# A change to a kernel

A Trainium2 kernel in Tile for eight cores. Each change is traced through the code before it is run; then its result is given, and at the end why.

## The inputs

From the reference program:

~~~python
kernel_name = 'mk_seq_postln_d1_jaxref_r4_31288a'
~~~

The reference program's inputs, by name, type and shape, before any split over the cores:

~~~text
L0_attn_x: bfloat16 [2, 2048, 256]
L0_attn_Wq: bfloat16 [256, 256]
L0_attn_Wk: bfloat16 [256, 256]
L0_attn_Wv: bfloat16 [256, 256]
L0_attn_Wo: bfloat16 [256, 256]
L0_attn_Wqp: bfloat16 [256, 256]
L0_attn_Wkp: bfloat16 [256, 256]
L0_attn_lambda_raw: bfloat16 [16]
L0_ffn_W1: bfloat16 [8, 256, 512]
L0_ffn_b1: bfloat16 [8, 512]
L0_ffn_W3: bfloat16 [8, 256, 512]
L0_ffn_b3: bfloat16 [8, 512]
L0_ffn_W2: bfloat16 [8, 512, 256]
L0_ffn_b2: bfloat16 [8, 256]
L0_ffn_Wg: bfloat16 [256, 8]
L0_ffn_bg: bfloat16 [8]
L0_ffn_Wf: bfloat16 [256, 256]
L0_ffn_bf: bfloat16 [256]
~~~

## The kernel

This version passes the check below.

~~~python
import math
import concourse.bass as bass
import concourse.tile as tile
from concourse import mybir
FP32 = mybir.dt.float32
BF16 = mybir.dt.bfloat16
I32 = mybir.dt.int32
ACT = mybir.ActivationFunctionType
ALU = mybir.AluOpType
AX = mybir.AxisListType
N_CORES = 8
S = 2048
D = 256
NH = 4
NE = 8
HID = 512
SHIFT = 22.0
HEADROOM = 66.0
L_MIN = 1.0e-26
FP16 = mybir.dt.float16
I16 = mybir.dt.int16
AMP_EPS = 1e-6
LN_EPS = 1e-5
GROUPS = [list(range(8))]
LAST = [0]
BLOCKS = [(0, 512), (512, 512), (1024, 512), (1536, 512)]
def input_shard_spec():
    col = (None, ("core_b", "hbm"))
    return {
        "L0_attn_Wq": col,
        "L0_attn_Wk": col,
        "L0_attn_Wv": col,
        "L0_attn_Wqp": col,
        "L0_attn_Wkp": col,
        "L0_attn_lambda_raw": (("core_b", "hbm"),),
    }
MAGIC = 1597463007.0
ONES = 1.0 + 0x3F80 / 2.0**23
def rsqrt_newton(nc, pool, out, var, mul, eps, n, tag):
    v = pool.tile([128, n], FP32, tag="nv" + tag, name="nv" + tag)
    vh = pool.tile([128, n], FP32, tag="nh" + tag, name="nh" + tag)
    y = pool.tile([128, n], FP32, tag="ny" + tag, name="ny" + tag)
    a = pool.tile([128, n], FP32, tag="na" + tag, name="na" + tag)
    nc.vector.tensor_scalar(v[:], var, mul, eps, op0=ALU.mult, op1=ALU.add)
    nc.vector.tensor_scalar(y[:].bitcast(I32), v[:].bitcast(I32), -0.5, MAGIC, op0=ALU.mult, op1=ALU.add)
    nc.vector.tensor_scalar(vh[:], v[:], -0.5, None, op0=ALU.mult)
    for it in range(2):
        dst = out if it == 1 else y[:]
        nc.vector.tensor_tensor(a[:], y[:], y[:], ALU.mult)
        nc.vector.tensor_tensor(a[:], a[:], vh[:], ALU.mult)
        nc.vector.scalar_tensor_tensor(dst, a[:], 1.5, y[:], op0=ALU.add, op1=ALU.mult)
def ln_stats(nc, pool, x, eng, T):
    st = pool.tile([128, 6], FP32, tag="ln_st", name="ln_st")[0:T]
    mv = pool.tile([128, 2], FP32, tag="ln_mv", name="ln_mv")[0:T]
    v = pool.tile([128, 1], FP32, tag="ln_v", name="ln_v")[0:T]
    vh = pool.tile([128, 1], FP32, tag="ln_vh", name="ln_vh")[0:T]
    y = pool.tile([128, 3], FP32, tag="ln_y", name="ln_y")[0:T]
    nc.vector.bn_stats(st, x)
    nc.vector.bn_aggr(mv, st)
    eng.tensor_scalar(v, mv[:, 1:2], LN_EPS, None, op0=ALU.add)
    eng.tensor_scalar(y[:, 0:1].bitcast(I32), v.bitcast(I32), -0.5, MAGIC, op0=ALU.mult, op1=ALU.add)
    eng.tensor_scalar(vh, v, -0.5, None, op0=ALU.mult)
    for i in range(2):
        a = pool.tile([128, 1], FP32, tag=f"ln_a{i}", name="ln_a")[0:T]
        eng.tensor_scalar(a, y[:, i : i + 1], y[:, i : i + 1], vh, op0=ALU.mult, op1=ALU.mult)
        eng.tensor_scalar(y[:, i + 1 : i + 2], a, 1.5, y[:, i : i + 1], op0=ALU.add, op1=ALU.mult)
    return mv[:, 0:1], y[:, 2:3]
def ln_stats_act(nc, pool, x, eps, T):
    st = pool.tile([128, 6], FP32, tag="ln_st", name="ln_st")[0:T]
    mv = pool.tile([128, 2], FP32, tag="ln_mv", name="ln_mv")[0:T]
    sd = pool.tile([128, 1], FP32, tag="ln_v", name="ln_sd")[0:T]
    rs = pool.tile([128, 1], FP32, tag="ln_vh", name="ln_rs")[0:T]
    nc.vector.bn_stats(st, x)
    nc.vector.bn_aggr(mv, st)
    nc.scalar.activation(sd, mv[:, 1:2], ACT.Sqrt, bias=eps[0:T])
    nc.vector.reciprocal(rs, sd)
    return mv[:, 0:1], rs
def kernel(tc, ins, outs):
    ET = mybir.EngineType
    with tc.manual_schedule(engines={ET.PE, ET.Activation, ET.DVE, ET.SP, ET.Pool}):
        _body(tc, ins, outs)
def _body(tc, ins, outs):
    nc = tc.nc
    out = outs[0]
    x = ins["L0_attn_x"]
    pid = nc.sync.partition_id()
    bidx = pid // 4
    ctx_pools = []
    def open_pool(cm):
        p = cm.__enter__()
        ctx_pools.append(cm)
        return p
    const = open_pool(tc.sbuf_pool(name="const", bufs=1))
    feat = open_pool(tc.sbuf_pool(name="feat", bufs=1))
    prep = open_pool(tc.sbuf_pool(name="prep", bufs=1))
    wts = open_pool(tc.sbuf_pool(name="wts", bufs=1))
    work = open_pool(tc.sbuf_pool(name="work", bufs=2))
    psS = open_pool(tc.psum_pool(name="psS", bufs=3))
    psR = open_pool(tc.psum_pool(name="psR", bufs=1))
    late, turn = [False], [0]
    def ring2(shape, dt, name):
        turn[0] ^= 1
        return psR.tile(shape, dt, tag="mo"[turn[0]], name=name)
    def ring(shape, dt, name):
        return ring2(shape, dt, name) if late[0] else psS.tile(shape, dt, tag="S", name=name)
    def kview(a, p=128):
        return a[:, :].rearrange("(c p) n -> p c n", p=p)
    ident = const.tile([128, 128], FP32, name="ident")
    identb = const.tile([128, 128], BF16, name="identb")
    nc.gpsimd.memset(ident[:], 1.0)
    nc.gpsimd.affine_select(
        out=ident[:], in_=ident[:], pattern=[[-1, 128]], compare_op=ALU.is_equal,
        fill=0.0, base=0, channel_multiplier=1,
    )
    nc.scalar.preload_act_table(ACT.Softplus)
    xs = feat.tile([128, 16, D], BF16, tag="xs", name="xs")
    xv = x[bass.ds(bidx, 1), :, :].rearrange("o (n p) d -> p (o n) d", p=128)
    for c in range(4):
        nc.sync.dma_start(out=xs[:, 4 * c : 4 * c + 4, :], in_=xv[:, 4 * c : 4 * c + 4, :])
    wqk = const.tile([128, 2, 128], BF16, name="wqk")
    wph = const.tile([128, 2, 128], BF16, name="wph")
    wv = const.tile([128, 2, 64], BF16, name="wv")
    lamb = const.tile([128, 1], BF16, name="lamb")
    nc.scalar.dma_start(out=wqk[:, :, 0:64], in_=kview(ins["L0_attn_Wq"]))
    nc.scalar.dma_start(out=wqk[:, :, 64:128], in_=kview(ins["L0_attn_Wk"]))
    nc.scalar.dma_start(out=wph[:, :, 0:64], in_=kview(ins["L0_attn_Wqp"]))
    nc.scalar.dma_start(out=wph[:, :, 64:128], in_=kview(ins["L0_attn_Wkp"]))
    nc.scalar.dma_start(out=wv[:], in_=kview(ins["L0_attn_Wv"]))
    for h in range(NH):
        src = ins["L0_attn_lambda_raw"][h : h + 1].unsqueeze(0).broadcast_to([16, 1])
        nc.gpsimd.dma_start(out=lamb[16 * h : 16 * h + 16, :], in_=src)
    idle = prep.tile([128, 512], BF16, tag="an", name="idle")
    nc.vector.memset(idle[:], 0.0)
    for _ in range(8):
        nc.tensor.matmul(
            ring2([128, 512], FP32, "warm")[:], lhsT=idle[:, 0:128], rhs=idle[:], start=True, stop=True
        )
    W13 = wts.tile([128, NE, 4, HID], BF16, name="W13")
    Wr = wts.tile([128, NE, HID], BF16, name="Wr")
    W2 = wts.tile([128, NE, 4, D], BF16, name="W2")
    def load13(e):
        nc.sync.dma_start(out=W13[0:64, e], in_=kview(ins["L0_ffn_W1"][e], 64))
        nc.sync.dma_start(out=W13[64:128, e], in_=kview(ins["L0_ffn_W3"][e], 64))
    def load2(e):
        nc.sync.dma_start(out=W2[:, e], in_=kview(ins["L0_ffn_W2"][e]))
    for lo, n in ((0, "L0_ffn_W1"), (64, "L0_ffn_W3")):
        nc.sync.dma_start(
            out=Wr[lo : lo + 64], in_=ins[n][:, 0, :].unsqueeze(0).broadcast_to([64, NE, HID])
        )
    Wo = wts.tile([128, 2, D], BF16, name="Wo")
    Wf = wts.tile([128, 2, D], BF16, name="Wf")
    Wg = wts.tile([128, 2, NE], BF16, name="Wg")
    Wgr = wts.tile([128, NE], BF16, name="Wgr")
    bg = wts.tile([1, NE], BF16, name="bg")
    Wgf = wts.tile([128, 2, NE], FP32, name="Wgf")
    b2T = wts.tile([128, 2, NE], BF16, name="b2T")
    b2f = wts.tile([NE, D], BF16, name="b2f")
    bfb = wts.tile([128, D], BF16, name="bfb")
    XR = wts.tile([128, len(BLOCKS), D], BF16, name="XR")
    nc.sync.dma_start(out=Wo[:], in_=kview(ins["L0_attn_Wo"]))
    nc.sync.dma_start(out=Wg[:], in_=kview(ins["L0_ffn_Wg"]))
    nc.sync.dma_start(out=Wgr[:], in_=ins["L0_ffn_Wg"][0:1, :].broadcast_to([128, NE]))
    nc.sync.dma_start(out=bg[:], in_=ins["L0_ffn_bg"][:].unsqueeze(0))
    nc.sync.dma_start(out=bfb[:], in_=ins["L0_ffn_bf"][:].unsqueeze(0).broadcast_to([128, D]))
    nc.sync.dma_start(out=Wf[:], in_=kview(ins["L0_ffn_Wf"]))
    with nc.allow_non_contiguous_dma("small bias load"):
        for kc in range(2):
            nc.sync.dma_start(
                out=b2T[:, kc, :], in_=ins["L0_ffn_b2"][:, 128 * kc : 128 * kc + 128].rearrange("e p -> p e")
            )
    def load_rows(blocks):
        for I in blocks:
            q0, W = BLOCKS[I]
            n = W // 8
            for b in range(2):
                xr = x[b, q0 : q0 + W, :].rearrange("(k s a) d -> s a k d", s=8, a=16)
                nc.sync.dma_start(
                    out=XR[n * b : n * b + n, I, :],
                    in_=xr[bass.ds(pid, 1)].rearrange("o a k d -> (o a) k d"),
                )
    for e in range(4):
        load13(e)
    load2(0)
    cw = const.tile([1, 2, 64], FP32, name="cw")
    nc.vector.memset(cw[:, 0], -2.04 / 16)
    nc.vector.memset(cw[:, 1], -0.1275 / 16)
    lneps = const.tile([128, 1], FP32, name="lneps")
    nc.vector.memset(lneps[:], LN_EPS)
    halfpi = const.tile([128, 1], FP32, name="halfpi")
    nc.vector.memset(halfpi[:], math.pi / 2)
    scol = const.tile([128, 1], FP32, name="scol")
    nc.vector.memset(scol[0:64, :], 0.25)
    nc.vector.memset(scol[64:128, :], 1.0)
    lcol = const.tile([128, 1], FP32, name="lcol")
    nc.vector.memset(lcol[64:128, :], 1.0)
    nc.vector.tensor_copy(identb[:], ident[:])
    bo = const.tile([128, 8], BF16, name="bo")
    nc.vector.memset(bo[:], 1.0)
    nc.gpsimd.affine_select(
        out=bo[:], in_=bo[:], pattern=[[-16, 8]], compare_op=ALU.is_ge,
        fill=0.0, base=0, channel_multiplier=1,
    )
    nc.gpsimd.affine_select(
        out=bo[:], in_=bo[:], pattern=[[16, 8]], compare_op=ALU.is_ge,
        fill=0.0, base=15, channel_multiplier=-1,
    )
    F = prep.tile([128, 4, S], BF16, tag="F", name="F")
    SelW = prep.tile([128, 16, 8, 16], BF16, name="SelW")
    nc.vector.memset(SelW[:].rearrange("p k g d -> p (k g d)").bitcast(FP32), ONES)
    nc.gpsimd.affine_select(
        out=SelW[:].rearrange("p k g d -> p (k g) d"), in_=SelW[:].rearrange("p k g d -> p (k g) d"),
        pattern=[[-1, 128], [0, 16]], compare_op=ALU.is_equal, fill=0.0, base=0, channel_multiplier=1,
    )
    V1 = feat.tile([128, 16, NH, 32], BF16, name="v1")
    nc.vector.memset(V1[:].rearrange("p n h d -> p (n h d)").bitcast(FP32), 0.0)
    nc.vector.memset(V1[:, :, :, 0:1], 1.0)
    dmask = const.tile([128, 2, 128], BF16, name="dmask")
    nc.vector.memset(dmask[:], 3.0e38)
    nc.gpsimd.affine_select(
        out=dmask[:], in_=dmask[:], pattern=[[0, 2], [1, 128]], compare_op=ALU.is_ge,
        fill=0.0, base=0, channel_multiplier=-1,
    )
    nc.gpsimd.memset(F[64:128, 3, :].bitcast(FP32), ONES)
    def sub(eng, e, k):
        eng.tensor_tensor(
            W13[:, e, 2 * k : 2 * k + 2], W13[:, e, 2 * k : 2 * k + 2],
            Wr[:, e, :].unsqueeze(1).broadcast_to([128, 2, HID]), ALU.subtract,
        )
    QF = [feat.tile([128, S], BF16, name=f"qf{p}") for p in range(2)]
    KF = [feat.tile([128, S], BF16, name=f"kf{p}") for p in range(2)]
    xT = prep.tile([128, 2, S], BF16, tag="xT", name="xT")
    amp = prep.tile([128, S], BF16, tag="amp", name="amp")
    sq = prep.tile([128, S], BF16, tag="sq", name="sq")
    th = prep.tile([128, S], FP16, tag="th", name="th")
    ab = prep.tile([128, S], FP16, tag="ab", name="ab")
    an = prep.tile([128, S], BF16, tag="an", name="an")
    H = [slice(0, 1024), slice(1024, 2048)]
    C = [slice(512 * c, 512 * c + 512) for c in range(4)]
    def proj(dst, w, c):
        for kc in range(2):
            nc.tensor.matmul(dst, lhsT=w[:, kc, :], rhs=xT[:, kc, C[c]], start=(kc == 0), stop=(kc == 1))
    def xpose(c):
        tp = ring2([128, 2, 4, 128], BF16, "tp")
        for kc in range(2):
            for n in range(4):
                nc.tensor.transpose(tp[:, kc, n, :], xs[:, 4 * c + n, 128 * kc : 128 * kc + 128], identb[:])
        nc.vector.tensor_copy(xT[:, :, C[c]].rearrange("p k (n t) -> p k n t", n=4), tp[:])
    pa = [psS.tile([128, 1024], FP32, tag="S", name="pa") for _ in range(2)]
    def proj_a(c):
        proj(pa[c // 2][:, 512 * (c % 2) : 512 * (c % 2) + 512], wqk, c)
    def proj_b(h):
        t = psS.tile([128, 1024], FP32, tag="S", name="pb")
        for c in range(2):
            proj(t[:, 512 * c : 512 * c + 512], wph, 2 * h + c)
        nc.scalar.activation(th[:, H[h]], t[:], ACT.Tanh)
    def inv_rms():
        ss = ring2([128, 128], FP32, "ss")
        for k in range(16):
            nc.tensor.matmul(
                ss[:, 8 * k : 8 * k + 8], lhsT=sq[:, 128 * k : 128 * k + 128], rhs=bo[:], start=True, stop=True
            )
        rs = prep.tile([128, 128], FP32, name="rs")
        rsqrt_newton(nc, prep, rs[:], ss[:], 1.0 / 16.0, AMP_EPS, 128, "amp")
        return rs
    def spread(rs):
        rTp = ring2([128, 128], FP32, "rTp")
        nc.tensor.transpose(rTp[:], rs[:], ident[:])
        rT = prep.tile([128, 128], BF16, name="rT")
        nc.vector.tensor_copy(rT[:], rTp[:])
        return rT
    def norm_amp(c, rT):
        ps = ring2([128, 4, 128], FP32, "ps")
        for k in range(4):
            nc.tensor.matmul(
                ps[:, k, :], lhsT=SelW[:, 4 * c + k].rearrange("p g d -> p (g d)"), rhs=rT[:],
                start=True, stop=True,
            )
        nc.vector.scalar_tensor_tensor(
            an[:, C[c]], amp[:, C[c]], lcol[:, 0:1], ps[:].rearrange("p k t -> p (k t)"),
            op0=ALU.mult, op1=ALU.mult,
        )
    def values(g):
        tv = ring2([128, 8, 64], FP32, "tv")
        for n in range(8):
            for kc in range(2):
                nc.tensor.matmul(
                    tv[:, n, :], lhsT=xT[:, kc, 128 * (8 * g + n) : 128 * (8 * g + n) + 128],
                    rhs=wv[:, kc, :], start=(kc == 0), stop=(kc == 1),
                )
        nc.vector.tensor_copy(V1[:, 8 * g : 8 * g + 8, :, 1:17], tv[:].rearrange("p n (h d) -> p n h d", h=NH))
    def absval(r):
        nc.vector.tensor_scalar(ab[:, r].bitcast(I16), th[:, r].bitcast(I16), 0x7FFF, None, op0=ALU.bitwise_and)
    PI = 3.1415925
    def sincos(r):
        nc.scalar.activation(sn[:, r], th[:, r], ACT.Sin, scale=PI)
        nc.scalar.activation(cs[:, r], ab[:, r], ACT.Sin, scale=-PI, bias=halfpi[:, 0:1])
    def features(r):
        nc.vector.tensor_tensor(F[:, 2, r], sn[:, r], an[:, r], ALU.mult)
        nc.vector.tensor_tensor(F[:, 1, r], cs[:, r], an[:, r], ALU.mult)
        for p in range(2):
            nc.sync.dma_start(out=KF[p][:, r], in_=F[64 + 32 * p : 96 + 32 * p, :, r])
            nc.sync.dma_start(out=QF[p][:, r], in_=F[32 * p : 32 * p + 32, :, r])
    most = const.tile([128, 2, 2], FP32, name="most")
    norms = const.tile([1, 2, 2], FP32, name="norms")
    over = const.tile([64, 2], BF16, name="over")
    def squares(h):
        sq2 = prep.tile([128, S // 2], BF16, tag="sq", name="sq2")
        nc.gpsimd.tensor_tensor(sq2[:], F[:, 0, H[h]], F[:, 0, H[h]], ALU.mult)
        return sq2
    def row_norms(h, sq2):
        s2 = ring2([128, 64], FP32, "s2")
        for k in range(8):
            nc.tensor.matmul(
                s2[:, 8 * k : 8 * k + 8], lhsT=sq2[:, 128 * k : 128 * k + 128], rhs=bo[:], start=True, stop=True
            )
        nc.vector.tensor_reduce(
            most[:, h], s2[:].rearrange("p (k z g) -> p z k g", k=8, z=2), axis=AX.XY, op=ALU.max
        )
        if h:
            nc.vector.tensor_tensor(most[:, 1], most[:, 1], most[:, 0], ALU.max)
        for z in range(2):
            nc.gpsimd.tensor_reduce(norms[:, h, z : z + 1], most[:, h, z : z + 1], axis=AX.C, op=ALU.max)
    def set_shift(h):
        sb = ring2([64, 1], FP32, "sb")
        for z in range(2):
            nc.tensor.matmul(sb[:], lhsT=cw[:, z], rhs=norms[:, h, z : z + 1], start=(z == 0), stop=(z == 1))
        nc.vector.tensor_scalar(
            over[:, h : h + 1], sb[:], (SHIFT + HEADROOM - 2.5) / 16, 0.0, op0=ALU.add, op1=ALU.min
        )
        nc.gpsimd.tensor_copy(F[0:64, 3, H[h]], over[:, h : h + 1].broadcast_to([64, S // 2]))
    xpose(0)
    xpose(1)
    proj_a(0)
    xpose(2)
    proj_a(1)
    nc.scalar.activation(amp[:, H[0]], pa[0][:], ACT.Softplus)
    xpose(3)
    proj_a(2)
    proj_a(3)
    nc.scalar.activation(amp[:, H[1]], pa[1][:], ACT.Softplus)
    nc.scalar.preload_act_table(ACT.Silu)
    nc.vector.tensor_tensor(sq[:, H[0]], amp[:, H[0]], amp[:, H[0]], ALU.mult)
    nc.vector.tensor_scalar(F[:, 0, H[0]], pa[0][:], scol[:, 0:1], None, op0=ALU.mult)
    nc.vector.tensor_tensor(sq[:, H[1]], amp[:, H[1]], amp[:, H[1]], ALU.mult)
    proj_b(0)
    rs = inv_rms()
    sq2 = squares(0)
    proj_b(1)
    nc.scalar.activation(lcol[0:64, :], lamb[0:64, :], ACT.Tanh)
    sc = feat.tile([128, 2, S], BF16, tag="xs", name="sc")
    sn, cs = sc[:, 0], sc[:, 1]
    absval(H[0])
    absval(H[1])
    rT = spread(rs)
    row_norms(0, sq2)
    nc.vector.tensor_scalar(lcol[0:64, :], lcol[0:64, :], 0.125, None, op0=ALU.mult)
    sincos(C[0])
    sincos(C[1])
    sincos(H[1])
    norm_amp(0, rT)
    set_shift(0)
    features(C[0])
    norm_amp(1, rT)
    nc.vector.tensor_scalar(F[:, 0, H[1]], pa[1][:], scol[:, 0:1], None, op0=ALU.mult)
    sq2 = squares(1)
    features(C[1])
    sub(nc.gpsimd, 1, 0)
    sub(nc.gpsimd, 1, 1)
    nc.scalar.preload_act_table(ACT.Exp)
    values(0)
    w_ready = set()
    full, fused = {}, {}
    def full_rows():
        for tag, lo, n in (("F", 0, 4), ("xT", 4, 2), ("amp", 6, 1), ("an", 7, 1)):
            w = prep.tile([128, n, 2, 2, HID], BF16, tag=tag, name="full" + tag)
            for e in range(lo, lo + n):
                full[e] = w[:, e - lo]
        for e in range(NE):
            for w in range(2):
                for half in range(2):
                    nc.sync.dma_start(
                        out=full[e][64 * half : 64 * half + 64, w],
                        in_=W13[64 * w : 64 * w + 64, e, half::2, :],
                    )
    def bias_rows(e):
        nc.sync.dma_start(out=W13[0:1, e, 0, :], in_=ins["L0_ffn_b1"][e : e + 1, :])
        nc.sync.dma_start(out=W13[64:65, e, 0, :], in_=ins["L0_ffn_b3"][e : e + 1, :])
        w_ready.add(e)
    def weight_prep():
        norm_amp(2, rT)
        norm_amp(3, rT)
        for e in range(1, 4):
            load2(e)
        for e in (4, 5):
            load13(e)
            load2(e)
        yield
        values(1)
        row_norms(1, sq2)
        yield
        yield
        yield
        yield
        set_shift(1)
        yield
        features(H[1])
        load_rows((0,))
        for e in (6, 7):
            load13(e)
            load2(e)
        load_rows((1, 2, 3))
        yield
        nc.vector.tensor_tensor(
            Wgf[:], Wg[:], Wgr[:].unsqueeze(1).broadcast_to([128, 2, NE]), ALU.subtract
        )
        nc.vector.tensor_copy(Wgf[0:1, 0, :], bg[:])
        yield
        fp = ring([NE, D], FP32, "fp")
        for kc in range(2):
            nc.tensor.matmul(fp[:], lhsT=b2T[:, kc, :], rhs=Wf[:, kc, :], start=(kc == 0), stop=(kc == 1))
        nc.vector.tensor_scalar(b2f[:], fp[:], 2.0, None, op0=ALU.mult)
        begin(fuse_out(), False)
        for e in (0, 2, 3, 4, 5, 6, 7):
            for k in range(2):
                yield
                sub(nc.vector if e in (0, 2, 3, 5) else nc.gpsimd, e, k)
                if e > 3:
                    yield
            bias_rows(e)
            if e == 0:
                bias_rows(1)
        full_rows()
    def fuse_out():
        W2f = prep.tile([128, len(LAST), 4, D], BF16, tag="th", name="W2f")
        w2T = prep.tile([128, 2, 4, 128], BF16, tag="ab", name="w2T")
        for i, e in enumerate(LAST):
            yield 2.0
            wp = psR.tile([128, 2, 4, 128], BF16, tag="m", name="wp")
            for kc in range(2):
                for hc in range(4):
                    nc.tensor.transpose(wp[:, kc, hc, :], W2[:, e, hc, 128 * kc : 128 * kc + 128], identb[:])
            nc.vector.tensor_copy(w2T[:], wp[:])
            for half in range(2):
                yield 1.5
                wf = psR.tile([128, 2, D], FP32, tag="m", name="wf")
                for hc in range(2):
                    for kc in range(2):
                        nc.tensor.matmul(
                            wf[:, hc], lhsT=w2T[:, kc, 2 * half + hc, :], rhs=Wf[:, kc, :],
                            start=(kc == 0), stop=(kc == 1),
                        )
                nc.vector.tensor_copy(W2f[:, i, 2 * half : 2 * half + 2], wf[:])
            fused[e] = W2f[:, i]
    state = [dict() for _ in BLOCKS]
    safe, smask = [False], [None]
    def score_unit(I, jb, pairs):
        q0, W = BLOCKS[I]
        n = len(pairs)
        w0 = max(0, 128 * jb - q0)
        Sc = psS.tile([128, 2, n, W], FP32, tag="S", name="Sc")
        for i, p in enumerate(pairs):
            for hh in range(2):
                r = slice(64 * hh, 64 * hh + 64)
                nc.tensor.matmul(
                    Sc[:, hh, i, w0:W], lhsT=KF[p][r, 128 * jb : 128 * jb + 128],
                    rhs=QF[p][r, q0 + w0 : q0 + W], start=True, stop=True,
                )
        P = work.tile([128, 2, n, W], BF16, tag="P", bufs=9, name="P")
        if safe[0] and 128 * jb >= q0:
            d = Sc[:, :, :, w0 : w0 + 128]
            nc.vector.tensor_tensor(
                d, d, smask[0][:].unsqueeze(1).unsqueeze(1).broadcast_to([128, 2, n, 128]), ALU.min
            )
        nc.scalar.activation(P[:, :, :, w0:W], Sc[:, :, :, w0:W], ACT.Exp, bias=0.0 if safe[0] else -SHIFT)
        return (I, jb, pairs, w0, P)
    def mask_unit(u):
        I, jb, pairs, w0, P = u
        if 128 * jb >= BLOCKS[I][0] and not safe[0]:
            d = P[:, :, :, w0 : w0 + 128]
            nc.vector.tensor_tensor(
                d, d, dmask[:, 0, :].unsqueeze(1).unsqueeze(1).broadcast_to([128, 2, len(pairs), 128]), ALU.min
            )
    def value_units(units):
        for I, jb, pairs, w0, P in units:
            q0, W = BLOCKS[I]
            st = state[I]
            if "O" not in st:
                st["O"] = psR.tile([128, W], FP32, tag="o", name="O")
            for i, p in enumerate(pairs):
                for hh in range(2):
                    h = 2 * p + hh
                    nc.tensor.matmul(
                        st["O"][32 * h : 32 * h + 32, w0:W], lhsT=V1[:, jb, h, :], rhs=P[:, hh, i, w0:W],
                        start=(jb == 0), stop=(jb == (q0 + W) // 128 - 1), tile_position=(0, 32 * h),
                    )
    low = const.tile([128, len(BLOCKS)], FP32, name="low")
    lows = const.tile([1, 8], FP32, name="lows")
    flag = const.tile([1, 1], I32, name="flag")
    def share_low():
        nb = len(BLOCKS)
        yield 1.5
        tl = ring([nb, 128], FP32, "tl")
        nc.tensor.transpose(tl[:], low[:], ident[:])
        l4 = work.tile([nb, 1], FP32, tag="sm", name="l4")
        nc.vector.tensor_reduce(l4[:], tl[:], axis=AX.X, op=ALU.min)
        yield 1.2
        t1 = ring([1, nb], FP32, "t1")
        nc.tensor.transpose(t1[:], l4[:], ident[0:nb, 0:nb])
        l1 = work.tile([1, 1], FP32, tag="rg", name="l1")
        nc.vector.tensor_reduce(l1[:], t1[:], axis=AX.X, op=ALU.min)
        yield 1.2
        with tc.collective(replica_groups=GROUPS, shared_outs=[lows[:]], sems=1) as cc:
            (sem,) = cc.sems
            inc = cc.remote_dma_broadcast_einops(
                lows[:].unsqueeze(2), l1[:], remote_sem=sem, repeat="R p f -> S p R f"
            )
            cc.wait_inc(sem, inc, acquire=[lows[:]])
        yield 5.0
        l1a = work.tile([1, 1], FP32, tag="nm", name="l1a")
        nc.vector.tensor_reduce(l1a[:], lows[:], axis=AX.X, op=ALU.min)
        nc.vector.tensor_scalar(flag[:], l1a[:], L_MIN, None, op0=ALU.is_le)
    def subtract_max():
        zero = prep.tile([32, S], BF16, tag="sq", name="zero")
        nc.vector.memset(zero[:], 0.0)
        for p in range(2):
            nc.sync.dma_start(out=QF[p][3::4, :], in_=zero[:])
        NQ = S // 128
        Mx = work.tile([128, NH, NQ], FP32, tag="xn", name="Mx")
        mc = work.tile([128, 4], FP32, tag="x2", name="mc")
        cmask = prep.tile([128, 128], FP32, tag="nvamp", name="cmask")
        smask[0] = prep.tile([128, 128], FP32, tag="nhamp", name="smask")
        nc.gpsimd.memset(smask[0][:], 3.0e38)
        nc.gpsimd.affine_select(
            out=smask[0][:], in_=smask[0][:], pattern=[[1, 128]], compare_op=ALU.is_ge,
            fill=-3.0e38, base=0, channel_multiplier=-1,
        )
        nc.gpsimd.memset(cmask[:], 3.0e38)
        nc.gpsimd.affine_select(
            out=cmask[:], in_=cmask[:], pattern=[[-1, 128]], compare_op=ALU.is_ge,
            fill=-3.0e38, base=0, channel_multiplier=1,
        )
        for h in range(NH):
            r = slice(64 * (h % 2), 64 * (h % 2) + 64)
            Q, K = QF[h // 2], KF[h // 2]
            for i in range(NQ):
                n = 128 * (i + 1)
                nch = (n + 511) // 512
                for c in range(nch):
                    w = min(512, n - 512 * c)
                    Sm = psS.tile([128, 512], FP32, tag="S", name="Sm")
                    nc.tensor.matmul(
                        Sm[:, 0:w], lhsT=Q[r, 128 * i : 128 * i + 128], rhs=K[r, 512 * c : 512 * c + w],
                        start=True, stop=True,
                    )
                    if c == nch - 1:
                        nc.vector.tensor_tensor(Sm[:, w - 128 : w], Sm[:, w - 128 : w], cmask[:], ALU.min)
                    nc.vector.tensor_reduce(mc[:, c : c + 1], Sm[:, 0:w], axis=AX.X, op=ALU.max)
                nc.vector.tensor_reduce(Mx[:, h, i : i + 1], mc[:, 0:nch], axis=AX.X, op=ALU.max)
        tm = ring([NH * NQ, 128], FP32, "tm")
        nc.tensor.transpose(tm[:], Mx[:].rearrange("p h i -> p (h i)"), ident[:])
        neg = work.tile([NH * NQ, 2, 128], BF16, tag="x1", name="neg")
        nc.vector.tensor_scalar(neg[:, 0], tm[:], -1.0, None, op0=ALU.mult)
        nc.vector.scalar_tensor_tensor(neg[:, 1], tm[:], -1.0, neg[:, 0], op0=ALU.mult, op1=ALU.subtract)
        for h in range(NH):
            for k in range(2):
                row = 64 * (h % 2) + 4 * k + 3
                nc.sync.dma_start(out=QF[h // 2][row : row + 1, :], in_=neg[NQ * h : NQ * h + NQ, k, :])
    def chain(I):
        q0, W = BLOCKS[I]
        nb = W // 128
        t = 16 * nb
        T = 2 * t
        st = state[I]
        Osb = work.tile([128, W], FP32, tag="Osb", name="Osb")
        nc.vector.tensor_copy(Osb[:], st["O"][:])
        yield 1.3
        Tp = ring([128, nb, NH, 32], FP32, "T")
        for k in range(nb):
            nc.tensor.transpose(
                Tp[:, k].rearrange("p h d -> p (h d)"), Osb[:, 128 * k : 128 * k + 128], ident[:]
            )
        rl = work.tile([128, nb, NH], FP32, tag="rl", name="rl")
        ls = work.tile([128, nb, NH], FP32, tag="x2", name="ls")
        nc.vector.tensor_scalar(ls[:], Tp[:, :, :, 0], L_MIN, None, op0=ALU.max)
        nc.vector.reciprocal(rl[:], ls[:])
        On = work.tile([128, nb, NH, 16], BF16, tag="On", name="On")
        nc.vector.tensor_tensor(
            On[:], Tp[:, :, :, 1:17], rl[:].unsqueeze(3).broadcast_to([128, nb, NH, 16]), ALU.mult
        )
        if not safe[0]:
            nc.vector.tensor_reduce(low[:, I : I + 1], ls[:], axis=AX.XY, op=ALU.min)
        rec = work.tile([t, 8, 64], BF16, tag="rec", name="rec")
        with tc.collective(replica_groups=GROUPS, shared_outs=[rec[:]], sems=1) as cc:
            (sem,) = cc.sems
            inc = cc.remote_dma_broadcast_einops(
                rec[:], On[:].rearrange("p k h d -> p k (h d)"), remote_sem=sem,
                rearrange="R (S a) b c -> S (a b) R c",
            )
            cc.wait_inc(sem, inc, acquire=[rec[:]])
        if I == len(BLOCKS) - 1 and not safe[0]:
            begin(share_low(), True)
        yield 6.0
        At = ring([128, 2, 2, t], BF16, "At")
        for kc in range(2):
            for b in range(2):
                nc.tensor.transpose(
                    At[:, kc, b, :],
                    rec[:, 4 * b + 2 * kc : 4 * b + 2 * kc + 2, :].rearrange("p r c -> p (r c)"),
                    identb[0:t, 0:t],
                )
        At_s = work.tile([128, 2, T], BF16, tag="At_s", name="At_s")
        nc.vector.tensor_copy(At_s[:].rearrange("p k (b t) -> p k b t", b=2), At[:])
        yield 1.0
        ao = ring([T, D], FP32, "ao")
        for kc in range(2):
            nc.tensor.matmul(ao[:], lhsT=At_s[:, kc, :], rhs=Wo[:, kc, :], start=(kc == 0), stop=(kc == 1))
        x1 = work.tile([T, D], FP32, tag="x1", name="x1")
        nc.vector.tensor_tensor(x1[:], ao[:], XR[0:T, I, :], ALU.add)
        mean, rs = ln_stats(nc, work, x1[:], nc.gpsimd, T)
        yield -3.6
        xn = work.tile([T, D], FP32, tag="xn", name="xn")
        nc.vector.tensor_scalar(xn[:], x1[:], mean, rs, op0=ALU.subtract, op1=ALU.mult)
        nc.vector.memset(xn[:, 0:1], 1.0)
        pairs = not late[0]
        if pairs:
            xm = work.tile([T, 4, 2, 64], BF16, tag="xm", name="xm")
            nc.vector.tensor_copy(
                xm[:], xn[:].rearrange("p (k d) -> p k d", k=4).unsqueeze(2).broadcast_to([T, 4, 2, 64])
            )
        xb = work.tile([T, D], FP32, tag="xb", bufs=3, name="xb")
        nc.gpsimd.tensor_scalar(xb[:], x1[:], mean, rs, op0=ALU.subtract, op1=ALU.mult)
        nc.gpsimd.tensor_add(xb[:], xb[:], bfb[0:T])
        st["xb"] = xb
        yield 1.4
        XX = ring([128, 2, 2, T], FP32, "Xt")
        Xt, Xb = XX[:, 0], XX[:, 1].bitcast(BF16).rearrange("p k (a t) -> p (k a) t", a=2)
        for kc in range(2):
            nc.tensor.transpose(Xt[:, kc, :], xn[:, 128 * kc : 128 * kc + 128], ident[0:T, 0:T])
        if pairs:
            for kc in range(4):
                nc.tensor.transpose(Xb[:, kc, :], xm[:, kc].rearrange("p r d -> p (r d)"), identb[0:T, 0:T])
            xTb = work.tile([128, 4, T], BF16, tag="xTb", name="xTb")
            nc.vector.tensor_copy(xTb[:], Xb)
            st["xTb"] = xTb
        xTf = work.tile([128, 2, T], FP32, tag="xTf", name="xTf")
        nc.vector.tensor_copy(xTf[:], Xt)
        xTn = work.tile([128, 2, T], BF16, tag="xTn", bufs=3, name="xTn")
        nc.gpsimd.tensor_copy(xTn[:], xTf[:])
        st["xTn"] = xTn
        yield 1.6
        yield
        lgp = ring([T, NE], FP32, "lgp")
        for kc in range(2):
            nc.tensor.matmul(lgp[:], lhsT=xTf[:, kc, :], rhs=Wgf[:, kc, :], start=(kc == 0), stop=(kc == 1))
        lg = work.tile([T, NE], FP32, tag="lg", name="lg")
        nc.vector.tensor_copy(lg[:], lgp[:])
        m8 = work.tile([T, 8], FP32, tag="m8", name="m8")
        nc.vector.max(m8[:], lg[:])
        nm = work.tile([T, 1], FP32, tag="nm", name="nm")
        nc.vector.tensor_scalar(nm[:], m8[:, 0:1], -1.0, None, op0=ALU.mult)
        yield -1.0
        ex = work.tile([T, NE], FP32, tag="ex", name="ex")
        sm = work.tile([T, 1], FP32, tag="sm", name="sm")
        nc.scalar.activation(ex[:], lg[:], ACT.Exp, bias=nm[:, 0:1], accum_out=sm[:, 0:1])
        yield -1.0
        rg = work.tile([T, 1], FP32, tag="rg", name="rg")
        nc.vector.reciprocal(rg[:], sm[:])
        gk = work.tile([T, NE], FP32, tag="gk", name="gk")
        nc.vector.scalar_tensor_tensor(gk[:], lg[:], m8[:, 1:2], ex[:], op0=ALU.is_ge, op1=ALU.mult)
        g = work.tile([T, NE], FP32, tag="g", bufs=3, name="g")
        nc.vector.tensor_scalar(g[:], gk[:], rg[:, 0:1], 0.5, op0=ALU.mult, op1=ALU.mult)
        st["g"] = g
        yield 1.2
        gTp = ring([NE, T], FP32, "gTp")
        nc.tensor.transpose(gTp[:], g[:], ident[0:T, 0:T])
        gT = work.tile([NE, T], BF16, tag="gT", bufs=3, name="gT")
        nc.vector.tensor_copy(gT[:], gTp[:])
        st["gT"] = gT
    final = len(BLOCKS) - 1
    items = [(I, e) for I in range(final) for e in range(NE)]
    items += [(final, e) for e in range(NE) if e not in LAST] + [(final, e) for e in LAST]
    todo = list(items)
    def next_item():
        if todo:
            I, e = todo[0]
            if ("xTn" if late[0] else "xTb") in state[I] and e in w_ready:
                todo.pop(0)
                return dict(I=I, e=e, T=BLOCKS[I][1] // 4)
        return None
    def up_proj(it, quarters):
        T, e = it["T"], it["e"]
        if "h1p" not in it:
            h13 = psS.tile([128, 2, 512], FP32, tag="S", name="h13")
            it["h1p"], it["h3p"] = (
                h13[:, i, 0 : 4 * T].rearrange("p (c t) -> p c t", c=4) for i in range(2)
            )
        st = state[it["I"]]
        for hc in quarters:
            cols = slice(128 * hc, 128 * hc + 128)
            if late[0]:
                for w, hp in enumerate((it["h1p"], it["h3p"])):
                    for kc in range(2):
                        nc.tensor.matmul(
                            hp[:, hc], lhsT=full[e][:, w, kc, cols], rhs=st["xTn"][:, kc, :],
                            start=(kc == 0), stop=(kc == 1),
                        )
                continue
            for kc in range(4):
                for lo, hp in ((0, it["h1p"]), (64, it["h3p"])):
                    nc.tensor.matmul(
                        hp[:, hc], lhsT=W13[lo : lo + 64, e, kc, cols],
                        rhs=st["xTb"][lo : lo + 64, kc, :], start=(kc == 0), stop=(kc == 3),
                    )
    def evacuate(it):
        h1s = work.tile([128, 4, it["T"]], BF16, tag="h1s", name="h1s")
        (nc.scalar.copy if late[0] else nc.vector.tensor_copy)(h1s[:], it["h1p"])
        it["h1s"] = h1s
    def product(it):
        z = work.tile([128, 4, it["T"]], BF16, tag="z", bufs=5, name="z")
        nc.vector.tensor_tensor(z[:], it["h1s"][:], it["h3p"], ALU.mult)
        it["z"] = z
    def squash(it):
        t = work.tile([128, 4, it["T"]], BF16, tag="t", bufs=4, name="t")
        nc.scalar.activation(t[:], it["z"][:], ACT.Tanh, scale=0.5)
        it["t"] = t
    def gate_up(it, quick=False):
        hh = work.tile([128, 4, it["T"]], BF16, tag="hh", bufs=5, name="hh")
        if quick:
            nc.vector.scalar_tensor_tensor(hh[:], it["t"][:], 1.0, it["z"][:], op0=ALU.add, op1=ALU.mult)
        else:
            nc.vector.tensor_scalar(it["t"][:], it["t"][:], 1.0, None, op0=ALU.add)
            nc.gpsimd.tensor_tensor(hh[:], it["t"][:], it["z"][:], ALU.mult)
        it["hh"] = hh
    whole = {}
    def halves(it, k):
        c = slice(2 * k, 2 * k + 2)
        if not k:
            for n, bufs in (("h1s", 2), ("z", 5), ("t", 4), ("hh", 5)):
                whole[n] = work.tile([128, 4, it["T"]], BF16, tag=n, bufs=bufs, name=n)
        h1s, z, t, hh = (whole[n][:, c] for n in ("h1s", "z", "t", "hh"))
        nc.scalar.copy(h1s, it["h1p"][:, c])
        nc.vector.tensor_tensor(z, h1s, it["h3p"][:, c], ALU.mult)
        yield
        nc.scalar.activation(t, z, ACT.Tanh, scale=0.5)
        yield
        nc.vector.scalar_tensor_tensor(hh, t, 1.0, z, op0=ALU.add, op1=ALU.mult)
        yield
    def down_proj(it, spare=False, between=None):
        st, d, T = state[it["I"]], it["e"], it["T"]
        fuse = it["I"] == final and d in LAST
        w2 = fused[d] if fuse else W2[:, d]
        if spare:
            y = psS.tile([T, D], FP32, tag="S", name="y")
        else:
            y = ring2([T, D], FP32, "y") if late[0] else psR.tile([T, D], FP32, tag="m", name="y")
        for hc in range(4):
            nc.tensor.matmul(y[:], lhsT=it["hh"][:, hc, :], rhs=w2[:, hc, :], start=(hc == 0), stop=(hc == 3))
        if between:
            between()
        gd = st["g"][:, d : d + 1]
        if fuse:
            nc.vector.scalar_tensor_tensor(st["xb"][:], y[:], gd, st["xb"][:], op0=ALU.mult, op1=ALU.add)
        elif "yacc" not in st:
            st["yacc"] = work.tile([T, D], FP32, tag="yacc", name="yacc")
            nc.vector.tensor_scalar(st["yacc"][:], y[:], gd, None, op0=ALU.mult)
        else:
            nc.vector.scalar_tensor_tensor(st["yacc"][:], y[:], gd, st["yacc"][:], op0=ALU.mult, op1=ALU.add)
        st["n"] = st.get("n", 0) + 1
        if st["n"] == (NE - len(LAST) if it["I"] == final else NE):
            begin(finish(it["I"]), False)
    def finish(I):
        q0, W = BLOCKS[I]
        t = W // 8
        T = 2 * t
        st = state[I]
        yacc, gT = st["yacc"], st["gT"]
        last = I == len(BLOCKS) - 1
        if not last:
            yield 1.2
        spare = (lambda *a: psS.tile(a[0], a[1], tag="S", name=a[2])) if last else ring
        Yt = spare([128, 2, T], FP32, "Yt")
        for kc in range(2):
            nc.tensor.transpose(Yt[:, kc, :], yacc[:, 128 * kc : 128 * kc + 128], ident[0:T, 0:T])
        yT = work.tile([128, 2, T], BF16, tag="yT", name="yT")
        nc.vector.tensor_copy(yT[:], Yt[:])
        yield 0.1 if last else 1.2
        fo = spare([T, D], FP32, "fo")
        nc.tensor.matmul(fo[:], lhsT=gT[:], rhs=b2f[:], start=True, stop=False)
        for kc in range(2):
            nc.tensor.matmul(fo[:], lhsT=yT[:, kc, :], rhs=Wf[:, kc, :], start=False, stop=(kc == 1))
        while last and st["n"] < NE:
            yield 0.1
        x2 = work.tile([T, D], FP32, tag="x2", name="x2")
        nc.vector.tensor_tensor(x2[:], fo[:], st["xb"][:], ALU.add)
        if last:
            mean, rs = ln_stats_act(nc, work, x2[:], lneps, T)
        else:
            mean, rs = ln_stats(nc, work, x2[:], nc.gpsimd, T)
            yield -3.6
        ob = work.tile([T, D], BF16, tag="ob", name="ob")
        nc.vector.tensor_scalar(ob[:], x2[:], mean, rs, op0=ALU.subtract, op1=ALU.mult)
        ev = prep.tile([T, 8, D], BF16, tag="sq", name="ev") if I % 2 else feat.tile([T, 8, D], BF16, tag="xs", name="ev")
        ov = out[:, q0 : q0 + W, :].rearrange("b (k s a) d -> b a k s d", s=8, a=16)
        half = [slice(t * b, t * b + t) for b in range(2)]
        if last:
            with tc.collective(replica_groups=GROUPS, shared_outs=[ev[:]], sems=2) as cc:
                inc = [
                    cc.remote_dma_broadcast_einops(ev[r], ob[r], remote_sem=sem, repeat="R p f -> S p R f")
                    for r, sem in zip(half, cc.sems)
                ]
                for b, r in enumerate(half):
                    cc.wait_inc(cc.sems[b], inc[b], acquire=[ev[r]])
                    nc.sync.dma_start(out=ov[b], in_=ev[r])
            return
        with tc.collective(replica_groups=GROUPS, shared_outs=[ev[:]], sems=1) as cc:
            (sem,) = cc.sems
            inc = cc.remote_dma_broadcast_einops(ev[:], ob[:], remote_sem=sem, repeat="R p f -> S p R f")
            cc.wait_inc(sem, inc, acquire=[ev[:]])
        for b in range(2):
            nc.sync.dma_start(out=ov[b], in_=ev[half[b]])
    chains = [weight_prep()]
    clock, due, calm, free = [0.0], {}, set(), set()
    def advance(dt=0.0, every=True):
        clock[0] += dt
        for c in list(chains):
            if (every or c not in calm or c in free) and (c not in due or due[c] <= clock[0]):
                wait = next(c, "end")
                if wait == "end":
                    chains.remove(c)
                else:
                    due[c] = clock[0] + abs(wait or 0.9)
                    (free.add if wait and wait < 0 else free.discard)(c)
    def begin(c, rush):
        chains.append(c)
        if not rush:
            calm.add(c)
    units = []
    for I, (q0, W) in enumerate(BLOCKS):
        u = [
            (I, jb, pairs)
            for jb in range((q0 + W) // 128)
            for pairs in ([(0,), (1,)] if W == 512 else [(0, 1)])
        ]
        units.append([u[i : i + 4] for i in range(0, len(u), 4)])
    steps = [st for u in units for st in u]
    def attend():
        late[0] = False
        prev_units = []
        unmasked = []
        flight = []
        ahead = score_unit(*steps[0][0])
        for k, step in enumerate(steps + [[]]):
            cur = next_item() if step and len(flight) < 4 else None
            for f in flight:
                f["age"] += 1
            done = []
            n = len(step)
            for i, u in enumerate(step):
                done.append(score_unit(*u) if i else ahead)
                if i == min(1, n - 1):
                    while unmasked and any(unmasked[0] is p for p in prev_units):
                        mask_unit(unmasked.pop(0))
                if cur and i == min(1, n - 1):
                    up_proj(cur, range(4))
                    evacuate(cur)
                    product(cur)
                for f in flight:
                    if f["age"] == 1 and i == min(1, n - 1):
                        squash(f)
                    if f["age"] == 1 and i == min(2, n - 1):
                        gate_up(f)
                I, jb = u[0], u[1]
                q0, W = BLOCKS[I]
                busy = 0.1 + 0.95 * (W - max(0, 128 * jb - q0)) / 512 * len(u[2]) * W / 512
                advance(busy + (0.6 if cur and i == min(1, n - 1) else 0.0), False)
                unmasked.append(done[-1])
                if len(unmasked) > 2:
                    mask_unit(unmasked.pop(0))
            while unmasked and any(unmasked[0] is u for u in prev_units):
                mask_unit(unmasked.pop(0))
            value_units(prev_units)
            clock[0] += 0.6
            if k + 1 < len(steps):
                ahead = score_unit(*steps[k + 1][0])
            if prev_units and (not step or step[0][0] != prev_units[0][0]):
                begin(chain(prev_units[0][0]), prev_units[0][0] == 0)
            if flight and flight[0]["age"] >= 2 and step and "g" in state[flight[0]["I"]]:
                down_proj(flight.pop(0))
            if step:
                advance()
            if cur:
                cur["age"] = 0
                flight.append(cur)
            prev_units = done
        late[0] = True
        for f in flight:
            if "t" not in f:
                squash(f)
                gate_up(f)
            f["age"] += 1
        while True:
            it = next_item()
            if it is None and todo:
                advance(0.55)
                if flight and "hh" in flight[0] and flight[0]["age"] >= 4 and "g" in state[flight[0]["I"]]:
                    down_proj(flight.pop(0))
                for f in flight:
                    f["age"] += 1
                continue
            if not todo:
                break
            up_proj(it, (0, 1))
            advance(0.55)
            up_proj(it, (2, 3))
            evacuate(it)
            for f in flight:
                f["age"] += 1
                if "t" not in f:
                    squash(f)
            product(it)
            it["age"] = 1
            for f in flight:
                if "hh" not in f:
                    gate_up(f, quick=len(todo) < 3)
            advance(0.55)
            flight.append(it)
            f = flight[0]
            if f["age"] >= 4 - (len(todo) < 2) and "g" in state[f["I"]]:
                flight.pop(0)
                down_proj(f)
            advance(0.55)
        up_proj(it, (0, 1))
        for f in flight:
            if "t" not in f:
                squash(f)
        second = dict(it)
        del second["h1p"]
        up_proj(second, (2, 3))
        advance(0.55)
        for f in flight:
            if "hh" not in f:
                gate_up(f)
        parts = [halves(it, 0), halves(second, 1)]
        for stage in range(2):
            for part in parts:
                next(part)
            if stage == 0:
                down_proj(flight.pop(0))
        while len(flight) > 1:
            down_proj(flight.pop(0))
        nc.scalar.preload_act_table(ACT.Sqrt)
        for part in parts:
            next(part)
        it["hh"] = whole["hh"]
        for f in flight:
            down_proj(f, True)
        flight.clear()
        down_proj(it, True, lambda: advance(0.55))
        while chains:
            advance(0.55)
    attend()
    again = nc.values_load(flag[0:1, 0:1], min_val=0, max_val=1)
    with tc.If(again != 0):
        subtract_max()
        safe[0] = True
        for st in state:
            st.clear()
        todo.extend(items)
        attend()
    for cm in reversed(ctx_pools):
        cm.__exit__(None, None, None)
~~~

## The check

Each version is built for the chip and then run in the instruction-level simulator with its race detector on. The run must end, and the outputs must be finite and agree with the reference within bounds. A version can fail by a data race, a semaphore race, a deadlock, NaN or inf, wrong values, a read of memory that it has not written, or a refusal by the build. The simulator fills memory that was never written with NaN and refuses most reads of bytes that still belong to an earlier tile. Tile gives a tile its slot at its first write; tiles of one tag take their slots in the order in which the code first writes them, while other ready work may be reordered; a deadlock over slots is found when the kernel is built.

## Change 1, to the kernel above

~~~diff
--- before.py
+++ after.py
@@ -453,45 +453,54 @@
             fused[e] = W2f[:, i]
     state = [dict() for _ in BLOCKS]
     safe, smask = [False], [None]
-    def score_unit(I, jb, pairs):
+    def unit_pieces(I):
         q0, W = BLOCKS[I]
-        n = len(pairs)
-        w0 = max(0, 128 * jb - q0)
-        Sc = psS.tile([128, 2, n, W], FP32, tag="S", name="Sc")
-        for i, p in enumerate(pairs):
+        j = q0 // 128
+        us = [[(jb, p, 0, 0)] for jb in range(j + 1) for p in range(2)]
+        us += [[(j + 1, p, 128, 0), (j + 3, p, 384, 384)] for p in range(2)]
+        us.append([(j + 2, 0, 256, 0), (j + 2, 1, 256, 256)])
+        return [(I, u) for u in us]
+    def diagonal(T, I, pieces):
+        if 128 * pieces[0][0] < BLOCKS[I][0]:
+            return None
+        return T[:].rearrange("p h (b c) -> p h b c", c=128)[:, :, 0 : 4 : pieces[-1][3] // 128 or 4, :]
+    def score_unit(I, pieces):
+        q0, W = BLOCKS[I]
+        Sc = psS.tile([128, 2, W], FP32, tag="S", name="Sc")
+        for jb, p, w0, c in pieces:
             for hh in range(2):
                 r = slice(64 * hh, 64 * hh + 64)
                 nc.tensor.matmul(
-                    Sc[:, hh, i, w0:W], lhsT=KF[p][r, 128 * jb : 128 * jb + 128],
+                    Sc[:, hh, c : c + W - w0], lhsT=KF[p][r, 128 * jb : 128 * jb + 128],
                     rhs=QF[p][r, q0 + w0 : q0 + W], start=True, stop=True,
                 )
-        P = work.tile([128, 2, n, W], BF16, tag="P", bufs=9, name="P")
-        if safe[0] and 128 * jb >= q0:
-            d = Sc[:, :, :, w0 : w0 + 128]
+        P = work.tile([128, 2, W], BF16, tag="P", bufs=9, name="P")
+        d = diagonal(Sc, I, pieces)
+        if safe[0] and d is not None:
             nc.vector.tensor_tensor(
-                d, d, smask[0][:].unsqueeze(1).unsqueeze(1).broadcast_to([128, 2, n, 128]), ALU.min
-            )
-        nc.scalar.activation(P[:, :, :, w0:W], Sc[:, :, :, w0:W], ACT.Exp, bias=0.0 if safe[0] else -SHIFT)
-        return (I, jb, pairs, w0, P)
+                d, d, smask[0][:].unsqueeze(1).unsqueeze(1).broadcast_to([128, 2, len(pieces), 128]), ALU.min
+            )
+        nc.scalar.activation(P[:], Sc[:], ACT.Exp, bias=0.0 if safe[0] else -SHIFT)
+        return (I, pieces, P)
     def mask_unit(u):
-        I, jb, pairs, w0, P = u
-        if 128 * jb >= BLOCKS[I][0] and not safe[0]:
-            d = P[:, :, :, w0 : w0 + 128]
+        I, pieces, P = u
+        d = diagonal(P, I, pieces)
+        if not safe[0] and d is not None:
             nc.vector.tensor_tensor(
-                d, d, dmask[:, 0, :].unsqueeze(1).unsqueeze(1).broadcast_to([128, 2, len(pairs), 128]), ALU.min
+                d, d, dmask[:, 0, :].unsqueeze(1).unsqueeze(1).broadcast_to([128, 2, len(pieces), 128]), ALU.min
             )
     def value_units(units):
-        for I, jb, pairs, w0, P in units:
+        for I, pieces, P in units:
             q0, W = BLOCKS[I]
             st = state[I]
             if "O" not in st:
                 st["O"] = psR.tile([128, W], FP32, tag="o", name="O")
-            for i, p in enumerate(pairs):
+            for jb, p, w0, c in pieces:
                 for hh in range(2):
                     h = 2 * p + hh
                     nc.tensor.matmul(
-                        st["O"][32 * h : 32 * h + 32, w0:W], lhsT=V1[:, jb, h, :], rhs=P[:, hh, i, w0:W],
-                        start=(jb == 0), stop=(jb == (q0 + W) // 128 - 1), tile_position=(0, 32 * h),
+                        st["O"][32 * h : 32 * h + 32, w0:W], lhsT=V1[:, jb, h, :], rhs=P[:, hh, c : c + W - w0],
+                        start=(jb == 0), stop=(jb == q0 // 128 + 2), tile_position=(0, 32 * h),
                     )
     low = const.tile([128, len(BLOCKS)], FP32, name="low")
     lows = const.tile([1, 8], FP32, name="lows")
@@ -835,13 +844,10 @@
         if not rush:
             calm.add(c)
     units = []
-    for I, (q0, W) in enumerate(BLOCKS):
-        u = [
-            (I, jb, pairs)
-            for jb in range((q0 + W) // 128)
-            for pairs in ([(0,), (1,)] if W == 512 else [(0, 1)])
-        ]
-        units.append([u[i : i + 4] for i in range(0, len(u), 4)])
+    for I in range(len(BLOCKS)):
+        u = unit_pieces(I)
+        n = -(-len(u) // 4)
+        units.append([u[len(u) * i // n : len(u) * (i + 1) // n] for i in range(n)])
     steps = [st for u in units for st in u]
     def attend():
         late[0] = False
@@ -869,9 +875,7 @@
                         squash(f)
                     if f["age"] == 1 and i == min(2, n - 1):
                         gate_up(f)
-                I, jb = u[0], u[1]
-                q0, W = BLOCKS[I]
-                busy = 0.1 + 0.95 * (W - max(0, 128 * jb - q0)) / 512 * len(u[2]) * W / 512
+                busy = 1.05
                 advance(busy + (0.6 if cur and i == min(1, n - 1) else 0.0), False)
                 unmasked.append(done[-1])
                 if len(unmasked) > 2:
@@ -883,7 +887,10 @@
             if k + 1 < len(steps):
                 ahead = score_unit(*steps[k + 1][0])
             if prev_units and (not step or step[0][0] != prev_units[0][0]):
-                begin(chain(prev_units[0][0]), prev_units[0][0] == 0)
+                c = chain(prev_units[0][0])
+                begin(c, prev_units[0][0] == 0)
+                if not step:
+                    due[c] = clock[0] + next(c)
             if flight and flight[0]["age"] >= 2 and step and "g" in state[flight[0]["I"]]:
                 down_proj(flight.pop(0))
             if step:
~~~

### Trace

1. Hunks in order.
 - `unit_pieces(I)`: new list of score units, tuples `(jb, p, w0, c)`.
 - `diagonal`: strided view of `Sc` or `P` as [128, 2, blocks, 128].
 - `score_unit`: `Sc` (psS tag `S`) and `P` (tag `P`, 9 slots) become [128, 2, 512], with pieces at column `c`.
 - `mask_unit`, `value_units`: same pieces; `stop` moves to `jb == q0 // 128 + 2`.
 - `units`: uneven steps instead of fours.
 - `busy = 1.05`: moves the clock that drives the generators.
 - `begin(chain)`: at the empty step, chain's first segment runs at once and `due` is set.

2. Coverage of the pieces. For I=1, q0=512, j=4. Blocks 0..4 give one full-width unit per pair. Then `[(5,p,128,0),(7,p,384,384)]` puts 384 columns at 0:384 and 128 at 384:512. Last, `[(6,0,256,0),(6,1,256,256)]` puts 256 and 256. Every (jb, p) with jb 0..7 appears once. Does `P[:] <- Exp(Sc[:])` read an unwritten column? 384+128 and 256+256 both fill 512, in both `hh` halves. Closed.

3. PSUM of `Sc`: 2×512×4 = 4096 bytes, two banks, one per `hh`. `r = slice(64*hh, ...)` makes hh a row tile. Could different row tiles write one bank? Row 0:64 always writes bank hh=0 and row 64:128 always bank hh=1, for both pieces and both p. No sharing. The second piece's `start=True` in the same bank clears bits over the whole bank; the Trainium skill's PSUM page says bits are cleared, not data, and nothing accumulates here. The first piece survives.

4. Mask view. `pieces[-1][3] // 128 or 4` parses as `(c // 128) or 4`: one piece gives step 4 (block 0), c=384 gives step 3 (blocks 0 and 3), c=256 gives step 2 (blocks 0 and 2). Each is the first 128 columns of a piece, i.e. the query block equal to the key block. Counts 1, 2, 2 match `len(pieces)` in the broadcast. A count that does not divide, 4 by 3, must round up; `half::2` and `3::4` already use stepped slices. The `None` test `128 * pieces[0][0] < q0` excludes exactly jb < j. In the mixed units every first jb is at least j+1. Operand rank stays four with one PSUM input in the safe path. Legal.

5. `value_units` accumulation. The first unit for each head has jb=0, w0=0 and `start=True` over all 512 columns, I=0 included (j=0). Each head owns quadrant 32h, so its zero region is separate. Later pieces write `w0:W` from `P[:, hh, c : c + W - w0]`: lengths 384 and 384, 128 and 128, 256 and 256. Issue order ends with j+2, where `stop` is; nothing follows it for that head. Sums are order independent apart from rounding. Closed.

6. Steps. Units per block: 5, 13, 21, 29; n = 2, 4, 6, 8; 20 steps as before. Sizes: 2,3 | 3,3,3,4 | 3,4,3,4,3,4 | 3,4,3,4,4,3,4,4. None exceeds 4, so `P` holds at most 4 previous + 4 current; `ahead` is written after `value_units(prev_units)`, so 9 slots serve. At n=2, squash and gate_up would share i=1, squash first. The unmasked queue is drained for `prev_units` before `value_units`. `step[0][0]` and `prev_units[0][0]` are both I.

7. Does the shorter first step let a `ring2` tile land on tag `o` while `O` is open? That would be a slot cycle, since psR has one slot per tag. Calls of `ring2` before `attend`: 8 warm, 4 xpose, inv_rms, spread, row_norms(0), norm_amp(0), set_shift(0), norm_amp(1), values(0): 19. Odd calls take `o`. Then norm_amp(2) is 20 `m`, norm_amp(3) 21 `o`, values(1) 22 `m`, row_norms(1) 23 `o`, set_shift(1) 24 `m`.
 Clock: 1.05 runs segment 1 (calls 20, 21), due 1.95; 2.10 runs segment 2 (22, 23), due 3.0. Both lie in step 0. `O` is first written by `value_units` at k=1, after 5.85. Only set_shift(1) comes later, at k=2 (clock 7.5), on `m`. Closed, with two units needed before `O` and two present in step 0 alone.

8. Later readiness. 1.05 exceeds the 0.9 default, so weight_prep takes one segment per unit: `features(H[1])` and `load_rows((0,))` at unit 7 (8.55), `Wgf` at 9.6, b2f at segment 9, `full_rows` near segment 32 of 68 units. Block 2's first score is issued after unit 18, later than features; V1 rows 8..15 came in segment 2. Late `up_proj` finds `full`. `values(1)` precedes the reuse of `xT`.

9. Chain 0. It begins at the end of k=2, clock 10.2, and copies `O` to `Osb` in that step's `advance()`; block 1's `O` is first written at k=3, after it. Its T segment runs at 12.3, At at 18.75, ao at 19.8 (XR issued long before), xn at 23.55, `xTb` at 25.65 in k=6. Items of block 0 run k=7..14. Gate `g` arrives inside k=7, about 31, before the first down_proj at age 2.

10. Slot cycles in chains: `xTb` has 2 slots by default. Chain 1 writes it near the end of k=11. Chain 2 begins at the end of k=12 and must pass waits of 1.3, 6.0, 1.0, 3.6 and 1.4, about k=18, after block 0's last read at k=14. Tags with 3 slots (`xb`, `gT`) need finish(0), begun near k=16, before chain 3 reaches them late. Chain ring tiles are written and read inside one segment. Flight stays near 3, within `z` 5, `t` 4, `hh` 5.

11. The empty step. `next(c)` runs `Osb <- O` and returns 1.3, a number. It follows the last `value_units`, `late` is still False and no ring tile is taken. It frees `o` before any late `ring2`, which is safer than before. `c` then continues through `advance`, not repeating a segment. The tail code is unchanged: `h13` twice is read in stage 0 before `y` and `fo` take tag `S`.

12. Safe rerun: `state` cleared, `steps` reused, `smask` broadcast matches step 4. Chain 3 again starts through the same lines. Nothing differs.

13. No fault found. The riskiest access is the `o` slot shared by row_norms(1) and `O`, closed by the second unit at 2.10 reaching due 1.95 inside step 0. Second is the packed `Sc` bank with two starts, closed by clear-bits-not-data. What remains is a shift in emission order deep in the tail that is not followed to every tile. The forecast is a pass.

Verdict before the run: it passes the check (chance of passing: 87 in 100).

### Result

The version passed the check.

## Why change 1 passed

A near version deadlocked:

~~~text
concourse.bass_interp.DeadlockException: Deadlock detected!
Tile lgp_2046 (needed by I-2047, InstMatmult from kernel.py::663) is waiting for a slot of tag 'o' of pool 'psR' (bufs=1); all of that tag's slots are held by O_1427.
If the tiles on a line above must be live at the same time, raise bufs= for their tag or give some of them another tag.
Core 0, ins I-2048, InstMatmult from kernel.py::663 deadlocked waiting for instruction I-2047, InstMatmult from kernel.py::663 to start in instruction I-2048
Core 0, ins I-2050, InstTensorCopy from kernel.py::665 deadlocked waiting for instruction I-2048, InstMatmult from kernel.py::663 to complete in instruction I-2050
[cut]
~~~

From that version to this one:

~~~diff
--- before.py
+++ after.py
@@ -888,5 +888,8 @@
                 ahead = score_unit(*steps[k + 1][0])
             if prev_units and (not step or step[0][0] != prev_units[0][0]):
-                begin(chain(prev_units[0][0]), prev_units[0][0] == 0)
+                c = chain(prev_units[0][0])
+                begin(c, prev_units[0][0] == 0)
+                if not step:
+                    due[c] = clock[0] + next(c)
             if flight and flight[0]["age"] >= 2 and step and "g" in state[flight[0]["I"]]:
                 down_proj(flight.pop(0))
~~~

The tightest place is the hand-over to `late[0] = True`. From there `ring` draws on `ring2`, whose `o` slot holds block 3's `O` until chain 3's first segment issues `Osb <- O`.

The near version only queued chain 3, and the empty step has no `advance()`. By the printed clock (counted, not run), chain 2 writes `xTb` at 85.8, at the end of k=18, and passes its bare `yield` at 91.2, due 92.1. The first late `advance(0.55)` reaches 92.35. Chain 2 stands earlier in `chains`, so it issues `lgp` first. Twenty-four earlier `ring2` calls make that the 25th, tag `o`.

The message names `lgp_2046` waiting for `O_1427`, block 3's, since chains 0 to 2 had already copied theirs. Its `InstTensorCopy` I-2050 waits on the `lgp` matmul, and `Osb`, which would free `O`, is issued behind it on the Vector queue, later in the same pass over `chains`. The rule comes from the code and message: with `bufs=1` and manual order, the old tile's last reader must be issued before work on the same engine that needs the slot.

`due[c] = clock[0] + next(c)` issues `Osb` before `late`. In the kernel before the change, the same count puts `lgp` in k=19's `advance()`, still on `psS`.

The trace in hindsight. The forecast was right. Step 11 decided it: the early `next(c)` "frees `o` before any late `ring2`". It never names chain 2's `lgp` as the competing tile, and step 13 ranks the `row_norms(1)` slot as riskiest instead, though step 7's 24 calls already put the next `ring2` on `o`. No printed number proves false. Step 4's rounding of a 4-by-3 slice was inferred; step 13 admits the tail was not followed. Step 12's "Nothing differs" was not counted for the rerun's clock and `ring2` turn. The pass settles the slot doubts for the paths that ran, and the build shows no slot cycle; it settles nothing about the chip.

To carry over. When a change regroups steps or alters a clock that paces generators, find which one next takes each single-slot tag after a mode switch, and check that the old tile's last reader is issued before it.
